# A change to a kernel

A Trainium2 kernel in raw Bass. Each change is traced through the code before it is run; then its result is given, and at the end why.

## The inputs

From the reference program:

~~~python
kernel_name = 'mk_audio_tower_d1_tok_audfeat1024_r4_93ba7c'
~~~

The reference program's inputs, by name, type and shape:

~~~text
x: float32 [32, 375, 256]
L0_tok_conv_w: float32 [256, 256, 2]
L0_tok_conv_b: float32 [256]
L0_tok_ln_gamma: float32 [256]
L0_tok_ln_beta: float32 [256]
L0_attn_W_q: float32 [256, 256]
L0_attn_W_k: float32 [256, 256]
L0_attn_W_v: float32 [256, 256]
L0_attn_W_o: float32 [256, 256]
L0_attn_W_down_kv: float32 [256, 64]
L0_attn_W_up_k: float32 [64, 256]
L0_attn_W_up_v: float32 [64, 256]
L0_ffn_gate_w: float32 [16, 256]
L0_ffn_Wg: float32 [16, 1024, 256]
L0_ffn_Wu: float32 [16, 1024, 256]
L0_ffn_Wd: float32 [16, 256, 1024]
L0_ffn_Sg: float32 [512, 256]
L0_ffn_Su: float32 [512, 256]
L0_ffn_Sd: float32 [256, 512]
~~~

## The kernel

This version passes the check below. Parts that the changes do not touch are left out, as marked.

~~~python
import numpy as np
import concourse.bass as bass
from concourse import mybir
from contextlib import ExitStack
F32, F16, I32 = mybir.dt.float32, mybir.dt.float16, mybir.dt.int32
ALU = mybir.AluOpType
ACT = mybir.ActivationFunctionType
AX = mybir.AxisListType
B, S, D = 32, 188, 256
HT = S // 2
TILES = 2 * B
T = B * S
NH, HD = 16, 16
E, CAP = 16, 2 * T // 16
FF, SF = 4 * D, 2 * D
DL = 64
ROW = D + E
WSCALE = 64.0
HSCALE = 4.0
EPS = 1e-5
RING = 4
CG = 4
CH = T // 8
NJ = CH // HT
SLOT_A, SLOT_B = 24, 32
SLOT_TILES = 6
GROUP = 4
# ... lines 28 to 38 stand in the diff
LEAD = 11
KR = 3 * HD
CW = 3 * 128
# ... lines 42 to 52 stand in the diff
W_SG = W_GATE + 2 * E
W_SU, W_SD = W_SG + 2 * SF, W_SG + 4 * SF
W_ALL = W_SD + 4 * D
class Chain:
    def __init__(self, eng, sem):
        self.eng, self.sem, self.base, self.n = eng, sem, 0, 0
    def link(self, ins):
        self.mark(ins)
        self.wait()
    def mark(self, ins):
        ins.then_inc(self.sem, 1)
        self.n += 1
    def wait(self):
        self.eng.wait_ge(self.sem, self.base + self.n)
    def enter(self, i, per):
        self.start, self.per, self.n = self.base + self.n, per, 0
        self.base = self.start + i * per
    def leave(self, trips):
        assert self.n == self.per, (self.n, self.per)
        self.base, self.n = self.start + trips * self.per, 0
def build(nc, x_t, conv_w, conv_b, gamma, beta, wq, wk_t, wv_t, wo, w_down, w_up_k, w_up_v, gate, s_g, s_u, s_d,
          e_g, e_u, e_d, const, select, blank, value_rows, out):
    xtab = nc.dram_tensor("token_table", (T, ROW), F32)
    sctab = nc.dram_tensor("score_table", (E, T), F32)
# ... lines 77 to 80 left out
    with ctx:
        def sb(name, shape, dt=F32):
            return ctx.enter_context(nc.sbuf_tensor(name, shape, dt))
        def sem(name):
            return ctx.enter_context(nc.semaphore(name))
        PSUM = ctx.enter_context(nc.psum_tensor("psum", [128, 8 * 512], F32))
        bank = [PSUM[:, 512 * i:512 * (i + 1)] for i in range(8)]
        C = sb("constants", [128, C_ALL])
        ident = C[:, C_ID:C_ID + 128]
        H = sb("hidden", [128, TILES, D])
        MV = sb("mean_var", [128, TILES, 2])
        RSTD = sb("rstd", [128, TILES, 1])
        WH = sb("weights_hi", [128, W_ALL], F16)
        WL = sb("weights_lo", [128, W_ALL], F16)
        ARENA = sb("arena", [128, 25000])
        class Place:
            def __init__(self, at=0):
                self.at = at
            def __call__(self, cols, dt=F32):
                words = cols if dt in (F32, I32) else (cols + 1) // 2
                v = ARENA[:, self.at:self.at + words]
                self.at += words
                assert self.at <= 25000, self.at
                return v if dt == F32 else v.bitcast(dt)
        at0 = Place()
        WS = at0(W_ALL)
# ... lines 107 to 123 left out
        at2.at = W_ALL
# ... lines 125 to 128 left out
        XF, QF, KF, VF = at2(2 * S), at2(2 * S), at2(2 * S), at2(2 * D)
# ... lines 130 to 140 left out
        at2.at = max(at2.at, at0.at)
        MT = [at2(S, F16) for _ in range(2)]
        V = [at2(3 * HP * 32) for _ in range(2)]
        at3 = Place()
# ... lines 145 to 173 stand in the diff
        XG = [at6(SLOT_TILES * ROW) for _ in range(2)]
        XGH, XGL = at6(2 * CAP, F16), at6(2 * CAP, F16)
        HEH, HEL = at6(8 * CAP, F16), at6(8 * CAP, F16)
# ... lines 177 to 232 left out
        def conv_groups(eng, body):
# ... lines 234 to 237 left out
                body(2 * i + 1, 1, 2)
            body(B // 2 - 2, 0, 3)
# ... lines 240 to 252 stand in the diff
        sh_out = [sem("sh_out0"), sem("sh_out1")]
# ... lines 254 to 260 stand in the diff
        idx_ready, xg_in, xg_set = sem("idx_ready"), [sem("xg_in0"), sem("xg_in1")], sem("xg_set")
        xgt_done, xgh_ready, xgl_ready = sem("xgt_done"), sem("xgh_ready"), sem("xgl_ready+2")
        egu_done, egel_ready, ehf_ready, ehh_ready, ehl_ready = (
            sem(n) for n in ("egu_done", "egel_ready", "ehf_ready+2", "ehh_ready", "ehl_ready+4"))
# ... lines 265 to 271 left out
        def slot_rows(m):
            return 128 if m < SLOT_TILES - 1 else CAP - 128 * (SLOT_TILES - 1)
        down_bank = (4, 5, 0, 1, 2, 3)
        def tokens(b):
# ... lines 276 to 290 stand in the diff
        @block.sync
        def _(sp):
            sp.dma_start(C[:, :], const).then_inc(const_in, 16)
            for dst, src in ((WKT, wk_t), (WVT, wv_t), (WDN, w_down)):
                sp.dma_start(dst.rearrange("p (c n) -> p c n", c=2), src.rearrange("(c p) n -> p c n", p=128)).then_inc(fold_in, 16)
# ... lines 296 to 298 left out
            for dst, src in ((BIAS, conv_b), (GAM, gamma), (BET, beta)):
                sp.dma_start(dst, src.rearrange("(a n) -> a n", a=1).broadcast_to((128, D))).then_inc(bias_in, 16)
# ... lines 301 to 325 left out
            def rows(dram, c, h2, low):
                return dram[c, low, :, :, :].rearrange("c (a h d) n -> h d (c a) n", h=2, d=HD)[h2]
            def read(blocks, dense, dram, c, lows, par, landed):
                for h2 in range(2):
                    for r in range(3):
# ... lines 331 to 333 left out
                        else:
                            dst = dense[par][p:p + HD, :].rearrange("p (a n) -> p a n", n=S)
# ... lines 336 to 341 left out
            def spread_halves(b, par):
# ... lines 343 to 366 left out
                if valid(c):
# ... lines 368 to 372 left out
                    for g in range(4):
                        sp.dma_start(RD[64 * (g % 2):64 * (g % 2) + 64, g // 2 * S:(g // 2 + 1) * S],
                                     heads[g].unsqueeze(1).broadcast_to((4, HD, S))).then_inc(rd_in, 16)
                write(k_dram, b + 3, KS2, kl_ready, k_out)
# ... lines 377 to 428 stand in the diff
                    hold(sp)
                    load(e, i)
            meet(sp)
        @block.gpsimd
        def _(pool):
# ... lines 434 to 488 left out
            meet(pool)
            def low_hidden(dst, f, hi, ready_in, count, ready):
# ... lines 491 to 519 stand in the diff
                hold(pool)
            def gather(par, m):
                n = slot_rows(m)
                nc.gpsimd.indirect_dma_start(
                    XG[par][0:n, m * ROW:(m + 1) * ROW], None, xtab[:, :],
                    bass.IndirectOffsetOnAxis(ap=IDXG[par][0:n, m:m + 1], axis=0)).then_inc(xg_in[par], 16)
# ... lines 526 to 560 left out
        def _(act):
            def copy(dst, src, scale=1.0):
                return nc.scalar.activation(dst, src, ACT.Copy, scale=scale)
# ... lines 564 to 622 left out
            def values(c, par):
# ... lines 624 to 629 left out
                for t, p0, n, q0, at, h2 in ((0, 0, 128, 0, 0, 0), (1, 64, 64, 0, 0, 1), (2, 0, 64, 64, 0, 1), (1, 0, TAIL, 0, D, 0), (2, 64, TAIL, 0, D, 1)):
                    src = VF[q0:q0 + n, at:at + D].rearrange("p (a h d) -> p a h d", h=2, d=HD)[:, :, h2, :]
                    dst = V[par][p0:p0 + n, :].rearrange("p (t a w) -> p t a w", t=3, w=32)[:, t, :, 0:HD]
# ... lines 633 to 670 left out
                    elif j == 7:
                        high(KS2[:, 0:2 * S], KF, b + 3, kf_ready, kh_ready, k_out)
# ... lines 673 to 678 stand in the diff
                copy(TOKH[:, k, :, at], turned_rows(b)).then_inc(rth_ready, 1)
            high_rows(0)
# ... lines 681 to 717 stand in the diff
                copy(WEH[par][:, c], WST[:, c], WSCALE).then_inc(wh_ready[i], 1)
            def high_tokens(e):
                for i in range(4):
                    act.wait_ge(xgt_done, 4 * e + i + 1)
                    c, t0, n = i % 2, 512 * (i // 2), (512, CAP - 512)[i // 2]
                    copy(XGH[:, c * CAP + t0:c * CAP + t0 + n], bank[6 + c][:, 0:n]).then_inc(xgh_ready, 1)
# ... lines 724 to 744 left out
        def _(dve):
# ... lines 746 to 751 left out
            for c in range(4):
                half = WS[:, W_CONV + 256 * c + 128 * (c % 2):W_CONV + 256 * c + 128 * (c % 2) + 128]
# ... lines 754 to 898 left out
            nc.vector.reciprocal(RSTD[0:HT, :, 0], SD2[0:HT, :]).then_inc(rstd2_done, 1)
            dve.wait_ge(rstd2_done, 1)
            def low_rows(b):
# ... lines 902 to 911 stand in the diff
                nc.vector.tensor_tensor(exps, logits, most.unsqueeze(3).broadcast_to((HT, 4, 4, E)), ALU.subtract).then_inc(lsub_done, 1)
# ... lines 913 to 927 stand in the diff
            find = Chain(dve, search)
            find.mark(nc.vector.tensor_copy(BITI, C[:, C_BIT:C_BIT + 32]))
            find.link(nc.vector.memset(THR, 0))
            def decide(r):
                dve.wait_ge(total_done, r + 1)
                find.link(nc.vector.tensor_scalar(GAIN, bank[7][:, 0:1], float(CAP), C[:, C_BIT + r:C_BIT + r + 1], ALU.is_ge, ALU.mult))
                find.link(nc.vector.tensor_tensor(THR, THR, GAIN, ALU.bitwise_or))
            def count(r):
                if r == 0:
# ... lines 937 to 945 stand in the diff
            def first_of_equal():
                dve.wait_ge(gt_total, 1)
                step.link(nc.vector.tensor_scalar(NEED, bank[6][:, 0:1], -1.0, float(CAP), ALU.mult, ALU.add))
# ... lines 949 to 959 left out
            def whole_slots():
# ... lines 961 to 963 left out
                step.wait()
                step.link(nc.vector.tensor_scalar(SAI[0:HT, :], SLI[0:HT, :], 5, None, ALU.arith_shift_right))
            def parts_of_slots():
# ... lines 967 to 1013 stand in the diff
                    ranks_of_hits()
                if s == done + 5:
                    slots_of_hits()
                if s == done + 6:
# ... lines 1018 to 1047 stand in the diff
                    dst = IDX[32 * i:32 * i + 32, :, :].rearrange("p (q k) m -> p q k m", k=QE)[:, :, ei]
                    nc.vector.tensor_copy(dst, src[:, :, :, i]).then_inc(idx_listed, 1)
            dve.sem_inc(xgl_ready, 2)
            dve.sem_inc(ehf_ready, 2)
            dve.sem_inc(eo_ready, 2)
            def low_expert(e, i, h, par):
                dve.wait_ge(wh_ready[i], 2 * e + h + 1)
                c = slice((2 * i + h) * 1024, (2 * i + h + 1) * 1024)
                nc.vector.scalar_tensor_tensor(WEL[par][:, c], WST[:, c], WSCALE, WEH[par][:, c],
                                               ALU.mult, ALU.subtract).then_inc(wl_ready[i], 1)
            def low_tokens(e, par, steps):
# ... lines 1059 to 1065 left out
                rows = XG[par].rearrange("p (m n) -> p m n", n=ROW)[:, :, bass.ds(D + e, 1)]
# ... lines 1067 to 1092 left out
        def _(pe):
# ... lines 1094 to 1245 left out
                    weigh(b, par, j)
                    job(b, par, j)
# ... lines 1248 to 1260 stand in the diff
                    n = 0
                    for c in range(2):
                        w = slice(w0 + c * SF + m * 128, w0 + c * SF + (m + 1) * 128)
# ... lines 1264 to 1269 stand in the diff
                if i + u == 0:
# ... lines 1271 to 1280 stand in the diff
                    x = slice(c * CHUNK + (2 * i + u) * HT, c * CHUNK + (2 * i + u + 1) * HT)
                    for a, w_ in split3(SHH[k % 2][:, x], SHL[k % 2][:, x], WH[:, w], WL[:, w]):
                        last = mm(bank[4 + i][0:HT, u * D:(u + 1) * D], a, w_, start=n == 0, stop=n == 11)
# ... lines 1284 to 1315 stand in the diff
            for s in range(STEPS):
                k, m = divmod(s, 4)
                if m == 0:
                    pe.wait_ge(rtl_ready, 2 * k + 2)
# ... lines 1320 to 1369 stand in the diff
                    pe.wait_ge(xg_set, 2)
                for i in steps:
# ... lines 1372 to 1378 left out
            def expert(e, par, first, last_):
# ... lines 1380 to 1400 left out
                for m in range(SLOT_TILES):
                    rows = slot_rows(m)
# ... lines 1403 to 1419 left out
def constants():
# ... lines 1421 to 1425 left out
    pos = np.arange(S)
    for t in range(3):
# ... lines 1428 to 1435 stand in the diff
    return c
def score_tables():
# ... lines 1438 to 1469 left out
~~~

## The check

Each version is built for the chip and then run in the instruction-level simulator with its race detector on. The run must end, and the outputs must be finite and agree with the reference within bounds. A version can fail by a data race, a semaphore race, a deadlock, NaN or inf, wrong values, a read of memory that it has not written, or a refusal by the build. The simulator fills memory that was never written with NaN and refuses most reads of bytes that still belong to an earlier tile.

## Change 1, to the kernel above

~~~diff
--- before.py
+++ after.py
@@ -28,11 +28,13 @@
 CHUNK = 2 * S
 KS = T // CHUNK
 STEPS = 4 * KS
-PREP = 15
-WHOLE = 5
+PREP = 8
+XRING = 6
 QUADS = 4
-FIRST = 23
+LOGITS = 8
+FIRST = 17
 ROUNDS = 30
+HOT = FIRST + ROUNDS + 8
 QE = 4
 QC = QE * 64
 HP = NH // 2
@@ -42,11 +44,11 @@
 HS = CW // 2
 TAIL = S - 128
 C_ID, C_ONES, C_LOW, C_DECAY = 0, 128, 256, 384
-C_TOK = C_DECAY + 3 * S
-C_BIT = C_TOK + 64
+C_VAL = C_DECAY + 3 * S
+C_BASE = C_VAL + 8
+C_BIT = C_BASE + 8
 C_EPS = C_BIT + 32
-C_ROW = C_EPS + 1
-C_EPS64 = C_ROW + 1
+C_EPS64 = C_EPS + 1
 C_ALL = C_EPS64 + 1
 W_CONV, W_Q, W_K, W_V, W_O = 0, 1024, 1536, 2048, 2560
 W_GATE = 3072
@@ -145,29 +147,31 @@
         TOKH, TOKL = (at3(2 * T, F16).rearrange("p (k c n) -> p k c n", k=KS, c=2) for _ in range(2))
         prep = at3.at
         XR = [at3(2 * D) for _ in range(RING)]
+        LT, SCT = ([Place(prep + (2 * i + j) * 2 * D)(CHUNK) for j in range(2)] for i in range(2))
         PSC = at3(TILES * E)
-        LT = at3(CHUNK)
-        SCT = [at3(2 * HT) for _ in range(2)]
-        LMAX, LSUM, LINV = at3(E), at3(E), at3(E)
+        SPARE = at3(256)
+        LMAX, LSUM, LINV = ([at3(E) for _ in range(2)] for _ in range(3))
         SD2 = at3(TILES)
-        B16, A16 = (Place(at3.at + i * CH)(8 * 128, F16) for i in range(2))
+        XR += [Place(at3.at + i * 2 * D)(2 * D) for i in range(2)]
+        A16, B16 = (Place(at3.at + i * CH)(8 * 128, F16) for i in range(2))
         SC8, HIT = at3(CH), at3(CH)
         BITI, THR, CAND, GAIN, COUNT = at3(32, I32), at3(1, I32), at3(1, I32), at3(1, I32), at3(1)
         CGT, CEQ, NEED, LASTC, OFF = at3(1), at3(1), at3(1), at3(1), at3(1)
-        I32T, ILOW = (Place(at3.at + i * CHUNK)(E // QE * SLOT_A) for i in range(2))
+        I32T = at3(E // QE * SLOT_A)
+        OFFSET = Place(at3.at)(2 * 8 * SLOT_A)
         SGEL, SHF = [at3(CHUNK) for _ in range(2)], [at3(CHUNK) for _ in range(RING)]
         SHH, SHL = ([at3(4 * CHUNK, F16) for _ in range(2)] for _ in range(2))
         SOUT = [at3(4 * D) for _ in range(2)]
         at5 = Place(prep)
         ONE, EQ, RANK = at5(CH), at5(CH), at5(CH)
-        SLI, TH16 = at5(8 * 128, I32), at5(8 * 128, F16)
+        SLI = at5(8 * 128, I32)
         SAI = Place(prep)(8 * 128, I32)
-        BO = [Place(i * 4096)(SLOT_B * QC, F16) for i in range(2)]
+        BO = [Place(i * T)(SLOT_B * QC, F16) for i in range(2)]
         HW = H[:, :, :].rearrange("p t n -> p (t n)")
-        AO = [HW[:, 9216:9216 + 24 * QC].bitcast(F16), Place(8192)(2 * 24 * QC, F16)]
+        AO = [HW[:, i * 12 * QC:(i + 1) * 12 * QC].bitcast(F16) for i in range(2)]
         IDX = sb("slot_tokens", [128, E, SLOT_TILES], I32)
-        WEH = [HW[:, i * 3072:(i + 1) * 3072].bitcast(F16) for i in range(2)]
-        WEL = [HW[:, 6144 + i * 3072:6144 + (i + 1) * 3072].bitcast(F16) for i in range(2)]
+        WEH = [HW[:, (1 - i) * 6144:(1 - i) * 6144 + 3072].bitcast(F16) for i in range(2)]
+        WEL = [HW[:, (1 - i) * 6144 + 3072:(2 - i) * 6144].bitcast(F16) for i in range(2)]
         EO = [HW[:, 12288 + i * 1536:12288 + (i + 1) * 1536] for i in range(2)]
         at6 = Place()
         WST = Place(25000 - 3 * 2048)(3 * 2048)
@@ -240,13 +244,13 @@
             body(B // 2 - 1, 1, 3)
         def hsplit(ap):
             return ap.rearrange("p (t n) -> p t n", t=2)
-        row_ready, row_out = [sem("row_ready0"), sem("row_ready1")], [sem(f"row_out{i}") for i in range(RING)]
+        row_ready, row_out = [sem("row_ready0"), sem("row_ready1")], [sem(f"row_out{i}") for i in range(XRING)]
         rt_done, rth_ready, rtl_ready = sem("rt_done"), sem("rth_ready"), sem("rtl_ready")
         lg_done, lt_ready, lb_done = sem("lg_done"), sem("lt_ready"), sem("lb_done")
         lmax_done, lsub_done, lexp_done = sem("lmax_done"), sem("lsub_done"), sem("lexp_done")
         lsum_done, score_ready, sct_done, sct_ready = sem("lsum_done"), sem("score_ready"), sem("sct_done"), sem("sct_ready")
         rstd2_in, rstd2_done = sem("sd_of_h1"), sem("rstd_of_h1")
-        score_out, sct_out = sem("score_out"), [sem("sct_out0"), sem("sct_out1")]
+        score_out, sct_out = sem("score_out"), sem("sct_out")
         sc8_in, gu_done, gel_ready, hf_ready, hh_ready, hl_ready = (
             sem(n) for n in ("sc8_in", "gu_done", "gel_ready", "hf_ready", "hh_ready", "hl_ready"))
         down_done, sh_added = sem("down_done"), sem("sh_added")
@@ -254,7 +258,7 @@
         search, count_ready, total_done = sem("search"), sem("count_ready"), sem("total_done")
         slots, gt_total, offs_done, slot_t_done, hot_ready, hot_used, hot_a, hot_row = (
             sem(n) for n in ("slots", "gt_total", "offs_done", "slot_t_done", "hot_ready", "hot_used", "hot_a", "hot_row"))
-        idx_done, idx_listed, ones_ready = sem("idx_done"), sem("idx_listed"), sem("ones_ready")
+        idx_listed, ones_ready = sem("idx_listed"), sem("ones_ready")
         w_in = [sem(f"w_in{i}") for i in range(3)]
         wh_ready = [sem(f"wh_ready{i}") for i in range(3)]
         wl_ready = [sem(f"wl_ready{i}") for i in range(3)]
@@ -276,15 +280,31 @@
             return b // 2, slice(b % 2 * S, b % 2 * S + S)
         def turned_rows(b):
             return bank[6 + b % 2][:, 0:2 * S].rearrange("p (c n) -> p c n", c=2)
+        def on_pool(b):
+            return b % 8 in (1, 3, 6)
+        def rows_ready(eng, b):
+            pooled = on_pool(b)
+            eng.wait_ge(row_ready[pooled], sum(on_pool(a) == pooled for a in range(b + 1)))
         def normal_rows(eng, tensor_scalar, b):
-            if b >= RING:
-                eng.wait_ge(rt_done, b - RING + 1)
-                eng.wait_ge(row_out[b % RING], 16 * (b // RING))
+            if b >= XRING:
+                eng.wait_ge(rt_done, b - XRING + 1)
+                eng.wait_ge(row_out[b % XRING], 32 * (b // XRING))
             for qt in range(2):
                 t = 2 * b + qt
-                last = tensor_scalar(XR[b % RING][0:HT, qt * D:(qt + 1) * D], H[0:HT, t, :], MV[0:HT, t, 0:1],
+                last = tensor_scalar(XR[b % XRING][0:HT, qt * D:(qt + 1) * D], H[0:HT, t, :], MV[0:HT, t, 0:1],
                                      RSTD[0:HT, t, :], ALU.subtract, ALU.mult)
-            last.then_inc(row_ready[b % 2], 1)
+            last.then_inc(row_ready[on_pool(b)], 1)
+        def row_batches(s, pooled):
+            return [b for b in range(XRING + 4 * s, min(XRING + 4 * s + 4, B)) if on_pool(b) == pooled]
+        def turned_batches(s, late):
+            first = 4 * s + 2 + 2 * late
+            return range(first, min(first + 2, B))
+        def in_two(eng, dst, src, landed):
+            for rows in (slice(0, 80), slice(80, HT)):
+                eng.dma_start(dst[rows], src[rows]).then_inc(landed, 16)
+        def row_slots_out(eng, slots_):
+            for i in slots_:
+                eng.wait_ge(row_out[i], 32 * len(range(i, B, XRING)))
         passed = sem("waits_passed")
         def hold(eng):
             eng.sem_inc(passed, 1)
@@ -377,52 +397,51 @@
             batches(sp, spread_halves)
             meet(sp)
             def rows_out(b):
-                sp.wait_ge(row_ready[b % 2], b // 2 + 1)
-                sp.dma_start(xtab[b * S:(b + 1) * S, 0:D].rearrange("(t p) n -> p t n", p=HT),
-                             XR[b % RING][0:HT, :].rearrange("p (t n) -> p t n", t=2)).then_inc(row_out[b % RING], 16)
+                rows_ready(sp, b)
+                in_two(sp, xtab[b * S:(b + 1) * S, 0:D].rearrange("(t p) n -> p t n", p=HT),
+                       XR[b % XRING][0:HT, :].rearrange("p (t n) -> p t n", t=2), row_out[b % XRING])
             def scores_out(q):
                 sp.wait_ge(score_ready, q + 1)
-                sp.dma_start(xtab[q * 16 * HT:(q + 1) * 16 * HT, D:ROW].rearrange("(t p) n -> p t n", p=HT),
-                             PSC[0:HT, q * 16 * E:(q + 1) * 16 * E].rearrange("p (t n) -> p t n", n=E)).then_inc(score_out, 16)
-            def turned_scores_out(q):
-                sp.wait_ge(sct_ready, q + 1)
-                for h in range(2):
-                    sp.dma_start(sctab[:, (2 * q + h) * CH:(2 * q + h + 1) * CH].rearrange("e (t n) -> t e n", n=HT),
-                                 SCT[q % 2][:, h * HT:(h + 1) * HT]).then_inc(sct_out[q % 2], 16)
+                in_two(sp, xtab[q * 16 * HT:(q + 1) * 16 * HT, D:ROW].rearrange("(t p) n -> p t n", p=HT),
+                       PSC[0:HT, q * 16 * E:(q + 1) * 16 * E].rearrange("p (t n) -> p t n", n=E), score_out)
+            def turned_scores_out(q2):
+                sp.wait_ge(sct_ready, q2 + 1)
+                for h in range(4):
+                    sp.dma_start(sctab[:, (4 * q2 + h) * CH:(4 * q2 + h + 1) * CH].rearrange("e (t n) -> t e n", n=HT),
+                                 SCT[q2][:, h * HT:(h + 1) * HT]).then_inc(sct_out, 16)
             def chunk_out(k):
                 sp.wait_ge(sh_added, 2 * k + 2)
-                sp.dma_start(out[k * CHUNK:(k + 1) * CHUNK, :].rearrange("(t p) n -> p t n", p=HT),
-                             SOUT[k % 2][0:HT, :].rearrange("p (t n) -> p t n", t=4)).then_inc(sh_out[k % 2], 16)
-            for b in range(RING):
+                in_two(sp, out[k * CHUNK:(k + 1) * CHUNK, :].rearrange("(t p) n -> p t n", p=HT),
+                       SOUT[k % 2][0:HT, :].rearrange("p (t n) -> p t n", t=4), sh_out[k % 2])
+            for b in range(XRING):
                 rows_out(b)
             for s in range(STEPS):
                 k, m = divmod(s, 4)
-                if RING + 2 * s < B:
-                    rows_out(RING + 2 * s)
-                    rows_out(RING + 2 * s + 1)
-                if m == 2 and 1 <= k <= QUADS:
-                    scores_out(k - 1)
-                if m == 0 and 2 <= k <= QUADS + 1:
-                    turned_scores_out(k - 2)
-                if s == 4 * QUADS + 4:
-                    for par in range(2):
-                        sp.wait_ge(sct_out[par], 32 * QUADS // 2)
+                for b in range(XRING + 4 * s, min(XRING + 4 * s + 4, B)):
+                    rows_out(b)
+                if s == LOGITS + 5:
+                    turned_scores_out(0)
+                if s == LOGITS + 6:
+                    turned_scores_out(1)
+                    sp.wait_ge(sct_out, 64 * 2)
+                    row_slots_out(sp, (4, 5))
                     sp.dma_start(SC8, sctab[:, :].rearrange("e (c n) -> (e c) n", c=8)).then_inc(sc8_in, 16)
-                if m == 3 and 1 <= k <= WHOLE:
-                    chunk_out(k - 1)
-                if m == 2 and k >= WHOLE + 2:
+                    for q in range(QUADS):
+                        scores_out(q)
+                if m == 2 and k >= 2:
                     chunk_out(k - 2)
             for k in range(KS - 2, KS):
                 chunk_out(k)
+            sp.wait_ge(down_done, STEPS)
             def load(e, i):
                 src = (e_g, e_u, e_d)[i]
                 sp.dma_start(WST[:, i * 2048:(i + 1) * 2048], src[e, :, :]).then_inc(w_in[i], 16)
-            sp.wait_ge(down_done, STEPS)
             load(0, 0)
             for par in range(2):
-                sp.wait_ge(sh_out[par], 16 * (KS // 2))
+                sp.wait_ge(sh_out[par], 32 * (KS // 2))
             load(0, 1)
             load(0, 2)
+            sp.wait_ge(xg_in[0], 16 * SLOT_TILES)
             with sp.Fori(1, E) as e:
                 for i in range(3):
                     sp.wait_ge(wl_ready[i], 2 * e)
@@ -491,29 +510,29 @@
                 pool.wait_ge(ready_in, count)
                 nc.gpsimd.tensor_tensor(dst, f, hi, ALU.subtract).then_inc(ready, 1)
             pool.wait_ge(rstd2_done, 1)
-            normal_rows(pool, nc.gpsimd.tensor_scalar, 1)
-            normal_rows(pool, nc.gpsimd.tensor_scalar, 3)
+            for b in range(XRING):
+                if on_pool(b):
+                    normal_rows(pool, nc.gpsimd.tensor_scalar, b)
             for s in range(STEPS):
                 k, m = divmod(s, 4)
-                if RING + 2 * s < B:
-                    normal_rows(pool, nc.gpsimd.tensor_scalar, RING + 2 * s + 1)
+                for b in row_batches(s, True):
+                    normal_rows(pool, nc.gpsimd.tensor_scalar, b)
                 c = slice(m * CHUNK, (m + 1) * CHUNK)
                 low_hidden(SHL[k % 2][:, c], SHF[m], SHH[k % 2][:, c], hh_ready, s + 1, hl_ready)
                 if s == FIRST:
                     pool.wait_ge(rt_done, B)
-                    for i in range(RING):
-                        pool.wait_ge(row_out[i], 16 * (B // RING))
-                    pool.wait_ge(score_out, 16 * QUADS)
-                    for par in range(2):
-                        pool.wait_ge(sct_out[par], 32 * QUADS // 2)
+                    row_slots_out(pool, range(XRING))
+                    pool.wait_ge(score_out, 32 * QUADS)
+                    pool.wait_ge(sct_out, 64 * 2)
                     nc.gpsimd.memset(ONE, 1.0).then_inc(ones_ready, 1)
-            pool.sem_inc(ehl_ready, RING)
-            pool.wait_ge(idx_listed, 16)
+            pool.wait_ge(hot_used, 3)
             for par in range(2):
                 nc.gpsimd.memset(XG[par][96:128, (SLOT_TILES - 1) * ROW:], 0.0).then_inc(xg_set, 1)
             for par in range(2):
-                pool.wait_ge(sh_out[par], 16 * (KS // 2))
+                pool.wait_ge(sh_out[par], 32 * (KS // 2))
+            pool.sem_inc(ehl_ready, RING)
             pool.wait_ge(xg_set, 2)
+            pool.wait_ge(idx_listed, 16)
             def list_slots(place, e, par, count):
                 nc.gpsimd.tensor_copy(place[par], IDX[:, e, :]).then_inc(idx_ready, 1)
                 pool.wait_ge(idx_ready, count)
@@ -673,6 +692,12 @@
             batches(act, batch)
             meet(act)
             nc.scalar.activation(SD2[0:HT, :], MV[0:HT, :, 1], ACT.Sqrt, bias=C[0:HT, C_EPS:C_EPS + 1]).then_inc(rstd2_in, 1)
+            def values_of_slots(q, half):
+                act.wait_ge(hot_a, q + 1)
+                ao = AO[q % 2][0:HT, :].rearrange("p (a j w) -> p a j w", a=SLOT_A, j=NJ)
+                for j in range(4 * half, 4 * half + 4):
+                    last = copy(ao[:, :, j], ao[:, :, j], C[0:HT, C_VAL + j:C_VAL + j + 1])
+                last.then_inc(hot_row, 1)
             def high_rows(b):
                 act.wait_ge(rt_done, b + 1)
                 k, at = tokens(b)
@@ -681,37 +706,43 @@
             high_rows(1)
             for s in range(STEPS):
                 k, m = divmod(s, 4)
+                for b in turned_batches(s, 0):
+                    high_rows(b)
                 act.wait_ge(gu_done, s + 1)
                 if s >= 2:
                     act.wait_ge(hf_ready, s - 1)
                 nc.scalar.activation(SGEL[s % 2], bank[2 * (s % 2)][:, 0:CHUNK], ACT.Gelu, scale=1.0 / WSCALE).then_inc(gel_ready, 1)
-                if s < PREP:
-                    high_rows(2 * s + 2)
-                if m == 1 and 1 <= k <= QUADS:
-                    act.wait_ge(lsub_done, k)
-                    v = PSC[0:HT, (k - 1) * 16 * E:k * 16 * E]
-                    nc.scalar.activation(v, v, ACT.Exp, scale=1.0 / WSCALE).then_inc(lexp_done, 1)
+                if s in (LOGITS + 2, LOGITS + 4):
+                    for q in range(s - LOGITS - 2, s - LOGITS):
+                        act.wait_ge(lsub_done, q + 1)
+                        v = PSC[0:HT, q * 16 * E:(q + 1) * 16 * E]
+                        nc.scalar.activation(v, v, ACT.Exp, scale=1.0 / WSCALE).then_inc(lexp_done, 1)
                 act.wait_ge(hf_ready, s + 1)
                 if m == 0 and k >= 2:
                     act.wait_ge(down_done, 4 * k - 4)
                 copy(SHH[k % 2][:, m * CHUNK:(m + 1) * CHUNK], SHF[m]).then_inc(hh_ready, 1)
-                if s < PREP:
-                    high_rows(2 * s + 3)
-                if m == 3 and 1 <= k <= QUADS:
-                    act.wait_ge(sct_done, k)
-                    if k >= 3:
-                        act.wait_ge(sct_out[(k - 1) % 2], 32 * ((k - 1) // 2))
-                    copy(SCT[(k - 1) % 2], bank[5][:, 0:2 * HT]).then_inc(sct_ready, 1)
-                if m == 3 and k < QUADS:
-                    act.wait_ge(lg_done, k + 1)
-                    if k >= 1:
-                        act.wait_ge(lb_done, k)
-                    copy(LT, bank[4][:, 0:CHUNK]).then_inc(lt_ready, 1)
+                for b in turned_batches(s, 1):
+                    high_rows(b)
+                if s in (LOGITS, LOGITS + 2):
+                    for i in range(2):
+                        q = s - LOGITS + i
+                        act.wait_ge(lg_done, q + 1)
+                        if s == LOGITS:
+                            row_slots_out(act, (i,))
+                        else:
+                            act.wait_ge(lb_done, 2)
+                        copy(LT[i], bank[6 + i][:, 0:CHUNK]).then_inc(lt_ready, 1)
+                if s in (LOGITS + 4, LOGITS + 5):
+                    i = s - LOGITS - 4
+                    act.wait_ge(sct_done, i + 1)
+                    row_slots_out(act, (2 + i,))
+                    copy(SCT[i], bank[6 + i][:, 0:4 * HT]).then_inc(sct_ready, 1)
+                if s in (HOT + 4, HOT + 5):
+                    values_of_slots(0, s - HOT - 4)
             for q in range(E // QE):
-                rows = AO[q % 2][0:HT, SLOT_A * QC:2 * SLOT_A * QC]
-                act.wait_ge(hot_ready, q + 1)
-                copy(rows, rows, C[0:HT, C_ROW:C_ROW + 1]).then_inc(hot_row, 1)
-            act.wait_ge(sh_added, 2 * KS)
+                for half in range(2):
+                    if q > 0:
+                        values_of_slots(q, half)
             def high_weights(e, i, h, par):
                 act.wait_ge(w_in[i], 16 * e + 16)
                 c = slice((2 * i + h) * 1024, (2 * i + h + 1) * 1024)
@@ -902,10 +933,10 @@
                 dve.wait_ge(rth_ready, b + 1)
                 k, at = tokens(b)
                 nc.vector.tensor_tensor(TOKL[:, k, :, at], turned_rows(b), TOKH[:, k, :, at], ALU.subtract).then_inc(rtl_ready, 1)
-            def logits_less_max(q):
+            def logits_less_max(q, i):
                 dve.wait_ge(lb_done, q + 1)
-                logits = bank[5][0:HT, :].rearrange("p (j g w) -> p j g w", j=4, g=4)[:, :, :, 0:E]
-                most = LMAX[0:HT, :].rearrange("p (j g) -> p j g", j=4)
+                logits = bank[6 + i][0:HT, :].rearrange("p (j g w) -> p j g w", j=4, g=4)[:, :, :, 0:E]
+                most = LMAX[q % 2][0:HT, :].rearrange("p (j g) -> p j g", j=4)
                 exps = PSC[0:HT, q * 16 * E:(q + 1) * 16 * E].rearrange("p (g j e) -> p j g e", g=4, j=4)
                 nc.vector.tensor_reduce(most, logits, AX.X, ALU.max).then_inc(lmax_done, 1)
                 dve.wait_ge(lmax_done, q + 1)
@@ -913,15 +944,15 @@
             def scores_of(q):
                 exps = PSC[0:HT, q * 16 * E:(q + 1) * 16 * E].rearrange("p (t n) -> p t n", n=E)
                 dve.wait_ge(lexp_done, q + 1)
-                nc.vector.tensor_reduce(LSUM[0:HT, :], exps, AX.X, ALU.add).then_inc(lsum_done, 1)
+                nc.vector.tensor_reduce(LSUM[q % 2][0:HT, :], exps, AX.X, ALU.add).then_inc(lsum_done, 1)
                 dve.wait_ge(lsum_done, 2 * q + 1)
-                nc.vector.reciprocal(LINV[0:HT, :], LSUM[0:HT, :]).then_inc(lsum_done, 1)
+                nc.vector.reciprocal(LINV[q % 2][0:HT, :], LSUM[q % 2][0:HT, :]).then_inc(lsum_done, 1)
                 dve.wait_ge(lsum_done, 2 * q + 2)
-                nc.vector.tensor_tensor(exps, exps, LINV[0:HT, :].unsqueeze(2).broadcast_to((HT, 16, E)), ALU.mult).then_inc(score_ready, 1)
+                nc.vector.tensor_tensor(exps, exps, LINV[q % 2][0:HT, :].unsqueeze(2).broadcast_to((HT, 16, E)), ALU.mult).then_inc(score_ready, 1)
             def down_out(k, i):
                 dve.wait_ge(down_done, 4 * k + 2 * i + 2)
                 if i == 0 and k >= 2:
-                    dve.wait_ge(sh_out[k % 2], 16 * (k // 2))
+                    dve.wait_ge(sh_out[k % 2], 32 * (k // 2))
                 nc.vector.scalar_tensor_tensor(
                     SOUT[k % 2][0:HT, i * 2 * D:(i + 1) * 2 * D], bank[4 + i][0:HT, :], 1.0 / (WSCALE * HSCALE),
                     H[0:HT, 4 * k + 2 * i:4 * k + 2 * i + 2, :].rearrange("p t n -> p (t n)"), ALU.mult, ALU.add).then_inc(sh_added, 1)
@@ -937,9 +968,35 @@
                     dve.wait_ge(sc8_in, 16)
                 find.link(nc.vector.tensor_tensor(CAND, THR, BITI[:, r:r + 1], ALU.bitwise_or))
                 nc.vector.tensor_scalar(HIT, SC8, CAND.bitcast(F32), None, ALU.is_ge, ALU.add, accum_out=COUNT).then_inc(count_ready, 1)
+            def quarter(v, q):
+                return v[0:HT, :].rearrange("p (j w) -> p j w", j=NJ)[:, :, q * 8 * QE:(q + 1) * 8 * QE]
+            def hot_part(n):
+                q, part = divmod(n, 4)
+                bo = BO[q % 2][0:HT, :].rearrange("p (b j w) -> p b j w", b=SLOT_B, j=NJ)
+                ao = AO[q % 2][0:HT, :].rearrange("p (a j w) -> p a j w", a=SLOT_A, j=NJ)
+                if part == 0 and q >= 2:
+                    dve.wait_ge(hot_used, q - 1)
+                if part < 2:
+                    for b_ in range(16 * part, 16 * part + 16):
+                        nc.vector.tensor_scalar(bo[:, b_], quarter(B16, q), float(b_), None, ALU.is_equal)
+                else:
+                    for a_ in range(12 * (part - 2), 12 * (part - 1)):
+                        last = nc.vector.tensor_scalar(ao[:, a_], quarter(A16, q), float(a_), None, ALU.is_equal)
+                    if part == 3:
+                        last.then_inc(hot_a, 1)
+            def tokens_of_slots(half):
+                dve.wait_ge(hot_used, 2 * half + 2)
+                found = bank[6 + half][:, 0:2 * 8 * SLOT_A].rearrange("p (q c a) -> p q c a", q=2, c=8)
+                offset = OFFSET.rearrange("p (q c a) -> p q c a", q=2, c=8)
+                base = C[:, C_BASE:C_BASE + 8].unsqueeze(2).broadcast_to((128, 8, SLOT_A))
+                for i in range(2):
+                    step.mark(nc.vector.scalar_tensor_tensor(offset[:, i], found[:, i], 0.0, base, ALU.is_gt, ALU.mult))
+                step.wait()
+                step.link(nc.vector.tensor_tensor(offset, offset, found, ALU.add))
+                both = I32T.rearrange("p (q a) -> p q a", q=4)[:, 2 * half:2 * half + 2]
+                step.link(nc.vector.tensor_reduce(both, offset.rearrange("p q c a -> p q a c"), AX.X, ALU.add))
             step = Chain(dve, slots)
             thr = THR.bitcast(F32)
-            tok = C[0:HT, C_TOK:C_TOK + 64].rearrange("p (j c) -> p j c", c=8)
             def above_threshold():
                 step.mark(nc.vector.tensor_scalar(HIT, SC8, thr, None, ALU.is_gt, ALU.add, accum_out=CGT))
                 step.link(nc.vector.tensor_scalar(EQ, SC8, thr, None, ALU.is_equal, ALU.add, accum_out=CEQ))
@@ -967,47 +1024,48 @@
                 step.mark(nc.vector.tensor_copy(A16[0:HT, :], SAI[0:HT, :]))
                 step.link(nc.vector.tensor_scalar(SLI[0:HT, :], SLI[0:HT, :], 31, None, ALU.bitwise_and))
                 step.link(nc.vector.tensor_copy(B16[0:HT, :], SLI[0:HT, :]))
-            normal_rows(dve, nc.vector.tensor_scalar, 0)
-            normal_rows(dve, nc.vector.tensor_scalar, 2)
-            low_rows(0)
-            low_rows(1)
+            for b in range(XRING):
+                if not on_pool(b):
+                    normal_rows(dve, nc.vector.tensor_scalar, b)
+                if b == 2:
+                    low_rows(0)
+                    low_rows(1)
             done = FIRST + ROUNDS
             for s in range(STEPS):
                 k, m = divmod(s, 4)
+                for b in turned_batches(s, 0):
+                    low_rows(b)
                 dve.wait_ge(gel_ready, s + 1)
                 if s >= RING:
                     dve.wait_ge(hl_ready, s - RING + 1)
                 nc.vector.scalar_tensor_tensor(SHF[m], bank[2 * (s % 2) + 1][:, 0:CHUNK], HSCALE / WSCALE, SGEL[s % 2],
                                                ALU.mult, ALU.mult).then_inc(hf_ready, 1)
-                if s < PREP:
-                    low_rows(2 * s + 2)
-                if RING + 2 * s < B:
-                    normal_rows(dve, nc.vector.tensor_scalar, RING + 2 * s)
-                if s < PREP:
-                    low_rows(2 * s + 3)
+                for b in row_batches(s, False)[:1]:
+                    normal_rows(dve, nc.vector.tensor_scalar, b)
+                for b in turned_batches(s, 1):
+                    low_rows(b)
+                for b in row_batches(s, False)[1:]:
+                    normal_rows(dve, nc.vector.tensor_scalar, b)
                 if FIRST < s <= done:
                     decide(s - FIRST - 1)
                 if FIRST <= s < done:
                     count(s - FIRST)
-                if m == 2 and 1 <= k <= WHOLE:
+                if m == 3 and k >= 1:
                     down_out(k - 1, 0)
-                    down_out(k - 1, 1)
-                if m == 3 and k > WHOLE:
-                    down_out(k - 1, 0)
-                if m == 1 and k > WHOLE + 1:
+                if m == 1 and k >= 2:
                     down_out(k - 2, 1)
-                if m == 0 and 1 <= k <= QUADS:
-                    logits_less_max(k - 1)
-                if m == 1 and 1 <= k <= QUADS:
-                    scores_of(k - 1)
+                if s in (LOGITS + 1, LOGITS + 3):
+                    for i in range(2):
+                        logits_less_max(s - LOGITS - 1 + i, i)
+                if s in (LOGITS + 2, LOGITS + 4):
+                    for i in range(2):
+                        scores_of(s - LOGITS - 2 + i)
                 if s == done:
                     dve.wait_ge(ones_ready, 1)
-                    step.mark(nc.vector.tensor_copy(TH16[0:HT, :].rearrange("p (j e c) -> p j e c", e=E, c=8),
-                                                    tok.unsqueeze(2).broadcast_to((HT, NJ, E, 8))))
                 if s == done + 1:
                     above_threshold()
                 if s == done + 2:
-                    step.link(nc.vector.tensor_tensor_scan(RANK, ONE, EQ, 0.0, ALU.mult, ALU.add))
+                    step.mark(nc.vector.tensor_tensor_scan(RANK, ONE, EQ, 0.0, ALU.mult, ALU.add))
                 if s == done + 3:
                     first_of_equal()
                 if s == done + 4:
@@ -1018,30 +1076,17 @@
                     whole_slots()
                 if s == done + 7:
                     parts_of_slots()
+                if s >= HOT:
+                    hot_part(s - HOT)
             down_out(KS - 2, 1)
+            for n in range(STEPS - HOT, STEPS - HOT + 2):
+                hot_part(n)
             down_out(KS - 1, 0)
             down_out(KS - 1, 1)
-            def quarter(v, q):
-                return v[0:HT, :].rearrange("p (j w) -> p j w", j=NJ)[:, :, q * 8 * QE:(q + 1) * 8 * QE]
-            for q in range(E // QE):
-                par = q % 2
-                if q >= 2:
-                    dve.wait_ge(hot_used, q - 1)
-                bo = BO[par][0:HT, :].rearrange("p (b j w) -> p b j w", b=SLOT_B, j=NJ)
-                ao = AO[par][0:HT, :].rearrange("p (h a j w) -> p h a j w", h=2, a=SLOT_A, j=NJ)
-                for b_ in range(SLOT_B):
-                    last = nc.vector.tensor_scalar(bo[:, b_], quarter(B16, q), float(b_), None, ALU.is_equal)
-                for a_ in range(SLOT_A):
-                    last = nc.vector.tensor_scalar(ao[:, 1, a_], quarter(A16, q), float(a_), None, ALU.is_equal)
-                last.then_inc(hot_a, 1)
-                dve.wait_ge(hot_a, q + 1)
-                nc.vector.tensor_tensor(ao[:, 0], ao[:, 1], quarter(TH16, q).unsqueeze(1).broadcast_to((HT, SLOT_A, NJ, 8 * QE)),
-                                        ALU.mult).then_inc(hot_ready, 1)
-            dve.wait_ge(idx_done, 2)
-            found = bank[0][:, 0:E // QE * 2 * SLOT_A].rearrange("p (q h a) -> p q h a", h=2, a=SLOT_A)
-            low_ = ILOW.rearrange("p (q a) -> p q a", a=SLOT_A)
-            step.link(nc.vector.tensor_copy(low_, found[:, :, 1]))
-            step.link(nc.vector.scalar_tensor_tensor(I32T.rearrange("p (q a) -> p q a", a=SLOT_A), found[:, :, 0], float(HT), low_, ALU.mult, ALU.add))
+            for n in range(STEPS - HOT + 2, 4 * E // QE):
+                hot_part(n)
+            for half in range(2):
+                tokens_of_slots(half)
             for ei in range(QE):
                 src = I32T[32 * ei:32 * ei + SLOT_B, :].rearrange("p (q m i) -> p q m i", m=SLOT_TILES, i=4)
                 for i in range(4):
@@ -1248,13 +1293,13 @@
             batches(pe, batch)
             meet(pe)
             def turn_rows(b):
-                pe.wait_ge(row_ready[b % 2], b // 2 + 1)
+                rows_ready(pe, b)
                 if b >= 2:
                     pe.wait_ge(rtl_ready, b - 1)
                 for c in range(2):
                     for qt in range(2):
                         last = nc.tensor.transpose(bank[6 + b % 2][:, c * S + qt * HT:c * S + (qt + 1) * HT],
-                                                   XR[b % RING][0:HT, qt * D + c * 128:qt * D + (c + 1) * 128], ident[0:HT, 0:HT])
+                                                   XR[b % XRING][0:HT, qt * D + c * 128:qt * D + (c + 1) * 128], ident[0:HT, 0:HT])
                 last.then_inc(rt_done, 1)
             def gate_up(k, m):
                 for i, w0 in enumerate((W_SG, W_SU)):
@@ -1264,6 +1309,9 @@
                         for w_, a in split3(WH[:, w], WL[:, w], TOKH[:, k, c, :], TOKL[:, k, c, :]):
                             last = mm(bank[2 * (m % 2) + i][:, 0:CHUNK], w_, a, start=n == 0, stop=n == 5)
                             n += 1
+                    if i == 0:
+                        for b in turned_batches(4 * k + m, 0):
+                            turn_rows(b)
                 last.then_inc(gu_done, 1)
             def down(n_):
                 k, i, u = n_ // 4, n_ // 2 % 2, n_ % 2
@@ -1271,10 +1319,6 @@
                     pe.wait_ge(hl_ready, 4 * k + 4)
                 if u == 0 and k >= 1:
                     pe.wait_ge(sh_added, 2 * k + i - 1)
-                if u == 0 and i == 1 and k < QUADS:
-                    pe.wait_ge(lsub_done, k + 1)
-                if u == 0 and i == 1 and k == QUADS:
-                    pe.wait_ge(sct_ready, QUADS)
                 n = 0
                 for c in range(4):
                     w = slice(W_SD + c * D, W_SD + (c + 1) * D)
@@ -1284,32 +1328,41 @@
                         n += 1
                 last.then_inc(down_done, 1)
             def turned_logits(q):
-                pe.wait_ge(rtl_ready, 8 * q + 8)
-                if q >= 1:
-                    pe.wait_ge(sh_added, 2 * q - 1)
+                pe.wait_ge(rtl_ready, B)
+                pe.wait_ge(lsub_done, q // 2 * 2)
                 n = 0
                 for c in range(2):
                     w = slice(W_GATE + c * E, W_GATE + c * E + 32)
                     for low_w, low_x in ((False, False), (True, False), (False, True)):
                         for g in range(4):
-                            last = mm(bank[4][32 * g:32 * g + 32, 0:CHUNK], (WL if low_w else WH)[:, w],
+                            last = mm(bank[6 + q % 2][32 * g:32 * g + 32, 0:CHUNK], (WL if low_w else WH)[:, w],
                                       (TOKL if low_x else TOKH)[:, 4 * q + g, c, :], start=n == 0, stop=n == 5)
                         n += 1
                 last.then_inc(lg_done, 1)
             def logits_back(q):
                 pe.wait_ge(lt_ready, q + 1)
-                if q >= 1:
-                    pe.wait_ge(sct_ready, q)
                 for j in range(4):
-                    last = nc.tensor.transpose(bank[5][0:HT, j * 128:(j + 1) * 128], LT[:, j * HT:(j + 1) * HT], ident)
+                    last = nc.tensor.transpose(bank[6 + q % 2][0:HT, j * 128:(j + 1) * 128], LT[q % 2][:, j * HT:(j + 1) * HT], ident)
                 last.then_inc(lb_done, 1)
-            def turn_scores(q):
-                pe.wait_ge(score_ready, q + 1)
-                pe.wait_ge(sh_added, 2 * q + 2)
-                for h in range(2):
-                    at = (2 * q + h) * 8 * E
-                    last = nc.tensor.transpose(bank[5][:, h * HT:(h + 1) * HT], PSC[0:HT, at:at + 8 * E], ident[0:HT, 0:HT])
+            def turn_scores(i):
+                pe.wait_ge(score_ready, 2 * i + 2)
+                pe.wait_ge(lsub_done, i + 3)
+                for h in range(4):
+                    at = (4 * i + h) * 8 * E
+                    last = nc.tensor.transpose(bank[6 + i][:, h * HT:(h + 1) * HT], PSC[0:HT, at:at + 8 * E], ident[0:HT, 0:HT])
                 last.then_inc(sct_done, 1)
+            def hot_quarter(q):
+                pe.wait_ge(hot_row, 2 * q + 2)
+                bo = BO[q % 2][0:HT, :].rearrange("p (b w) -> p b w", b=SLOT_B)
+                ao = AO[q % 2][0:HT, :].rearrange("p (a w) -> p a w", a=SLOT_A)
+                for c in range(8):
+                    to = slice(q % 2 * 8 * SLOT_A + c * SLOT_A, q % 2 * 8 * SLOT_A + (c + 1) * SLOT_A)
+                    for j in range(NJ):
+                        for ei in range(QE):
+                            col = j * 8 * QE + ei * 8 + c
+                            last = mm(bank[6 + q // 2][32 * ei:32 * ei + 32, to], bo[:, :, col], ao[:, :, col],
+                                      start=j == 0, stop=j == NJ - 1)
+                last.then_inc(hot_used, 1)
             turn_rows(0)
             turn_rows(1)
             done = FIRST + ROUNDS
@@ -1320,50 +1373,39 @@
                 if s >= 2:
                     pe.wait_ge(hf_ready, s - 1)
                 gate_up(k, m)
-                if s < PREP:
-                    turn_rows(2 * s + 2)
-                    turn_rows(2 * s + 3)
-                if m == 0 and 1 <= k <= QUADS:
-                    logits_back(k - 1)
-                if m == 3 and 1 <= k <= QUADS:
-                    turn_scores(k - 1)
-                if m == 3 and k < QUADS:
-                    turned_logits(k)
-                if m == 1 and 1 <= k <= WHOLE:
-                    for i in range(4):
-                        down(4 * k - 4 + i)
-                if s >= 4 * WHOLE + 5:
+                for b in turned_batches(s, 1):
+                    turn_rows(b)
+                if s in (LOGITS, LOGITS + 2):
+                    for i in range(2):
+                        turned_logits(s - LOGITS + i)
+                if s in (LOGITS + 1, LOGITS + 3):
+                    for i in range(2):
+                        logits_back(s - LOGITS - 1 + i)
+                if s in (LOGITS + 4, LOGITS + 5):
+                    turn_scores(s - LOGITS - 4)
+                if s >= 5:
                     down(s - 5)
                 if FIRST < s <= done:
                     pe.wait_ge(count_ready, s - FIRST)
                     mm(bank[7][:, 0:1], C[:, C_ONES:C_ONES + 128], COUNT, start=True, stop=True).then_inc(total_done, 1)
                 if s == done + 2:
-                    pe.wait_ge(slots, 3)
+                    pe.wait_ge(slots, 2)
                     mm(bank[6][:, 0:1], C[:, C_ONES:C_ONES + 128], CGT, start=True, stop=True)
                     mm(bank[6][:, 1:2], C[:, C_LOW:C_LOW + 128], CEQ, start=True, stop=True).then_inc(gt_total, 1)
                 if s == done + 5:
-                    pe.wait_ge(slots, 10)
+                    pe.wait_ge(slots, 9)
                     mm(bank[7][:, 0:1], C[:, C_LOW:C_LOW + 128], LASTC, start=True, stop=True).then_inc(offs_done, 1)
                 if s == done + 6:
-                    pe.wait_ge(slots, 13)
+                    pe.wait_ge(slots, 12)
                     for j in range(NJ):
                         last = nc.tensor.transpose(bank[6 + j // 4][0:HT, (j % 4) * 128:(j % 4 + 1) * 128], RANK[:, j * HT:(j + 1) * HT], ident)
                     last.then_inc(slot_t_done, 1)
+                if s == HOT + 7:
+                    hot_quarter(0)
             for n_ in range(STEPS - 5, STEPS):
                 down(n_)
-            for q in range(E // QE):
-                par = q % 2
-                pe.wait_ge(hot_row, q + 1)
-                bo = BO[par][0:HT, :].rearrange("p (b w) -> p b w", b=SLOT_B)
-                ao = AO[par][0:HT, :].rearrange("p (ha w) -> p ha w", ha=2 * SLOT_A)
-                for j in range(NJ):
-                    for c in range(8):
-                        for ei in range(QE):
-                            col = j * 8 * QE + ei * 8 + c
-                            last = mm(bank[0][32 * ei:32 * ei + 32, q * 2 * SLOT_A:(q + 1) * 2 * SLOT_A], bo[:, :, col], ao[:, :, col],
-                                      start=j + c == 0, stop=j + c == NJ + 6)
-                last.then_inc(hot_used, 1)
-            pe.drain().then_inc(idx_done, 2)
+            for q in range(1, E // QE):
+                hot_quarter(q)
             def token_transposes(e, par, steps):
                 if 0 in steps:
                     pe.wait_ge(xg_in[par], 48 * e + 96 - 48 * par)
@@ -1428,8 +1470,8 @@
         at = t * 128 + p
         decay = np.exp(-0.01 * np.abs(at[:, None] % HS - pos[None])) / 16 / WSCALE ** 2
         c[:, C_DECAY + t * S:C_DECAY + (t + 1) * S] = np.where(at[:, None] % HS < S, decay, 0.0)
-    c[:, C_TOK:C_TOK + 64] = (np.arange(8)[None] * NJ + np.arange(NJ)[:, None]).reshape(64)
-    c[:, C_ROW] = p
+    c[:, C_VAL:C_VAL + 8] = p[:, None] + 1 + HT * np.arange(NJ)[None]
+    c[:, C_BASE:C_BASE + 8] = CH * np.arange(8)[None] - 1
     c[:, C_BIT:C_BIT + 32] = 2.0 ** np.maximum(29 - np.arange(32), 0)
     c[:, C_EPS] = EPS
     c[:, C_EPS64] = EPS * WSCALE ** 2
~~~

### Trace

1. The hunks in order.
   - Constants: LOGITS=8, FIRST=17, HOT=55, XRING=6; C_VAL and C_BASE replace C_TOK and C_ROW.
   - Arena: LT and SCT lie on XR[0..3], XR[4..5] lie under SC8/HIT, A16 and B16 swap, and OFFSET lies on SGEL. BO, AO, WEH and WEL move.
   - Semaphores: row_out has six entries, sct_out becomes one, idx_done goes.
   - Helpers: `on_pool`, `rows_ready`, `in_two` and the batch lists.
   - sync: 32 per split DMA, a later scores_out, and a new wait on `xg_in[0]`.
   - gpsimd: new row lists, and memsets after `hot_used` 3.
   - scalar: `values_of_slots`, LT/SCT at steps 8 to 13, and the final `sh_added` wait removed.
   - vector: `hot_part`, `tokens_of_slots`, a new down_out schedule.
   - tensor: turns inside gate_up, logits in banks 6/7, `hot_quarter`.
   - constants(): the new columns.

2. Row ring. Step s produces batches 4s+6..4s+9 and turns 4s+2..4s+5.
   - s=0: PE turns 2,3 inside gate_up and 4,5 after it. Batches 0..5 are made beforehand: pool 1,3; vector 0,2,4,5.
   - turn_rows(4) needs rtl_ready 3, which is low_rows(2), early in vector step 0. That needs ACT's high_rows(2), placed ahead of its gu_done wait. No cycle.
   - s=3: vector makes 18,20,21. Batch 18 needs rt_done 13 (turned by step 2). Batch 20 needs 15, so batch 14, turned inside gate_up 3.
   - s=6: batches 30,31. At s=7 the early turns are 30,31 and the late range is empty.
   - Could `row_out` be met half-way? The wait is 32*(b//6), and batch b's own DMAs follow b's row_ready, so only the full earlier total meets it.

3. Logits. s=8: `turned_logits` 0,1 wait `rtl_ready` 32, so banks 6/7 have been read.
   - ACT writes LT[0], LT[1] at prep+0 and prep+512 after `row_slots_out(act, (i,))` (XR DMAs read) and lg_done (PE transposes finished earlier).
   - s=9: logits_back, then the vector subtract. s=10: logits 2,3 need lsub_done 2; LT is reused after lb_done 2.
   - turn_scores(0) waits score_ready 2 and lsub_done 3, so bank 6 is free; turn_scores(1) waits 4 and 4. PSC columns for i=0 are 0..511, quads 0 and 1.
   - SCT[i] waits for slot 2+i. Each SCT has 376 columns, inside a 512-word slot.
   - sct_out totals 2*64=128, as waited.

4. SC8 sits at a..a+752 and HIT at a+752..a+1504; XR[4], XR[5] span a..a+1024. The sync queue waits sct_out 128 and row slots 4,5 before the SC8 DMA. HIT is first written after `sc8_in`. BITI begins at a+1504, clear of XR[5]. ONE is written only after pool waits all row slots, score_out 128 and sct_out 128. EQ and RANK follow `ones_ready`. SLI ends at prep+3280, inside SPARE's end of prep+3328.

5. Arena sum: TOKH and TOKL end at 12032, SPARE at 15360, HIT at 17024, I32T at 17161, SGEL at 17913, SHF at 19417, SHH/SHL at 22425, SOUT at 24473. In bytes that is 97892 against 100000. It fits, and is 352 words less than before.

6. Shared expert. down(s-5) starts at s=5 with hl_ready 4.
   - down(4) at s=9 needs sh_added 1, which is down_out(0,0) at s=7. down(6) at s=11 needs 2, from s=9.
   - At the end, down(60) needs 29, down_out(14,0) at s=63. down(62) needs 30, down_out(14,1), traced before hot_part(9).
   - ACT at s=4k needs down_done 4k-4; PE issues down(4k-5) in that same step, right after gate_up.
   - chunk_out(k-2) at 4k+2 follows down_out(k-2,1) at 4k+1. Counts of 32 agree.

7. Slot counts. Without the TH16 mark, above_threshold brings slots to 2. The scan became a mark, so does anything read RANK unfinished? The next `step.link` in first_of_equal waits for the total that includes it. PE's 3, 10, 13 became 2, 9, 12, consistent with one fewer increment.

8. Hot parts. n=0 runs at s=55.
   - BO[0] is words 0..4096 (TOKH chunks 0..10); BO[1] is 6016..10112 (TOKL chunks 0..10). gel_ready 56 means gate_up through chunk 13 is finished with them.
   - AO[0] and AO[1] are H tiles 0..11 and 12..23, whose down_outs ended long before.
   - ACT scales quarter 0 at s=59,60 after hot_a 1 (s=58). PE runs hot_quarter(0) at s=62 on hot_row 2.
   - Does hot_part(8) at s=63 deadlock on hot_used 1? Its producer precedes PE's step 63 and needs only ACT's step 60. It closes.
   - n=12 waits hot_used 2, produced after PE's last down and ACT's quarter 1, on hot_a 2 from n=7. PE's last downs need only down_out(14,1), which is issued earlier. No circle.

9. Values. AO holds p+1+94j, at most 752, exact in f16. Each matmul writes 24 columns at q%2*192+24c, starting at j=0 and stopping at j=7. Another c's start clears bits over the whole bank and quadrant; the Trainium skill (PSUM) says data is kept, and the earlier c group is complete. No two groups are open at once in a quadrant. Two quarters use 384 columns, within one bank.
   - `tokens_of_slots` adds 752c-1 where found is positive, giving 752c+94j+p, then sums over c. Empty slots give 0. All 128 partitions are written by four 32-row outputs.
   - Is the drain's removal harmful? The Trainium skill (TensorE) says matmuls complete in program order, so hot_used on the last one suffices. Half 0 reads bank 6 while PE may write bank 7: different banks.
   - OFFSET lies on SGEL; vector has waited down_done 64, which follows hf_ready 64.
   - Operands: at most one PSUM input each, fp32, `base` a broadcast of SBUF constants.

10. Expert overlays. WEH[0]/WEL[0] now lie on H words 6144..12288 (chunks 6..11). ACT lost its sh_added wait. Is H still being read? w_in needs down_done 64, and down(62) needed sh_added 30, so chunks 0..14 are read. Chunk 15 begins at 15360, beyond EO[1]'s end.
   - WEH[1]/WEL[1] lie on AO[0]/AO[1]. Expert 1's weights load after `xg_in[0]` 96, hence after idx_listed 16, hence hot_used 4. The calls that choose par are left out.
   - XG's memset covers partitions 96..127 after hot_used 3, BO[0]'s last use; gathers follow idx_listed. The gathers do not depend on the loads that sync is holding, so no hang.
   - xg_in[0] reaches 96 from six gathers of 16, and PE's own wait for e=0 is 96.

11. Weighing. No fault has been found. The riskiest new access is the weights of the odd experts over AO while the slot matmuls may run; `sp.wait_ge(xg_in[0], 16 * SLOT_TILES)` closes it. Next is the BO write over token tables, closed by gel_ready. What remains is in lines left out (the use of par, and the rest of at6). The forecast is a pass.

Verdict before the run: it passes the check (chance of passing: 82 in 100).

### Result

The version passed the check. It also gave the right result on a Trainium2 chip.

## Why change 1 passed

A near version failed with a data race:

~~~text
PsumBankConflict: PSUM bank conflict (core 0): DVE READ(psum) and the earlier PE WRITE(psum) both use PSUM bank 6, partitions 0-31, and nothing orders them: the earlier instruction is PE instruction #6442 and engine DVE is only synchronized with PE instructions through #6410.
Prior Instruction I-8794 :  PE Matmult out=[dt.float32@psum_set+3354:[[4096, 128], [1, 94]]] in=[dt.float32@constants_set:[[998, 94], [1, 94]], dt.float32@arena_set+14464:[[25000, 94], [1, 128]]] start_tensor_calc=True stop_tensor_calc=True is_transpose=True tile_size=(128, 128) tile_position=(0, 0)  update:S[sct_done]++1
[cut]
~~~

From that version to this one:

~~~diff
--- before.py
+++ after.py
@@ -158,6 +158,6 @@
         BITI, THR, CAND, GAIN, COUNT = at3(32, I32), at3(1, I32), at3(1, I32), at3(1, I32), at3(1)
         CGT, CEQ, NEED, LASTC, OFF = at3(1), at3(1), at3(1), at3(1), at3(1)
+        I32T = at3(E // QE * SLOT_A)
         OFFSET = Place(at3.at)(2 * 8 * SLOT_A)
-        I32T = at3(E // QE * SLOT_A)
         SGEL, SHF = [at3(CHUNK) for _ in range(2)], [at3(CHUNK) for _ in range(RING)]
         SHH, SHL = ([at3(4 * CHUNK, F16) for _ in range(2)] for _ in range(2))
@@ -1347,4 +1347,5 @@
             def turn_scores(i):
                 pe.wait_ge(score_ready, 2 * i + 2)
+                pe.wait_ge(lsub_done, i + 3)
                 for h in range(4):
                     at = (4 * i + h) * 8 * E
~~~

The tightest place is the reuse of bank 6 by `turn_scores(0)`. Quads 0 and 2 share that bank, and the vector engine reads quad 2's logits there in `logits_less_max(2, 0)` at step 11. PE writes the turned scores of quads 0 and 1 into it at step 12. `pe.wait_ge(score_ready, 2 * i + 2)` asks only for 2, which `scores_of(1)` reaches at step 10, before that read. `gate_up`'s wait at step 12, hf_ready 11, also comes from vector step 10.

`pe.wait_ge(lsub_done, i + 3)` closes the gap: lsub_done 3 comes from quad 2's subtract. For i=1 it adds nothing, since score_ready 4 already follows lsub_done 4.

The near version lacks this line. Its message names PE's transpose with `S[sct_done]++1` at psum 3354, which is 6*512+3*94, reading arena 14464, which is PSC's 14080 plus 384: `turn_scores(0)`, h=3. The DVE read is not named; likely it is `logits_less_max(2, 0)`.

The rule is the message's and the Trainium skill's (PSUM): two engines on one bank and quadrant need an order. The old kernel had it because `turn_scores(q)` waited not only for the scores of the same q but also for `sh_added` 2q+2, which comes from `down_out(q, 1)`, the last read of bank 5 before it. The other near difference, OFFSET laid over I32T, is not in this message; its effect was not run.

The trace in hindsight. The forecast was right. Step 3 decided it: "turn_scores(0) waits score_ready 2 and lsub_done 3, so bank 6 is free". Step 11 ranked the AO overlay as riskiest, although the near run broke at bank 6.

Step 6 is false in "right after gate_up": at step 8 both `turned_logits` calls, and at step 12 `turn_scores(0)`, stand between `gate_up` and `down(s - 5)`. Their waits are met by vector steps 7, 10 and 11, so no cycle follows.

Step 8 is false in "need only down_out(14,1)": `down(60)` also waits for hl_ready 64 and for sh_added 29.

The later slot counts in step 7 and the use of par in step 10 rest on left-out lines; the pass settles them for the simulator, and the separate chip run gave the right result.

To carry over. When a change moves several stages onto alternating PSUM banks, find the last reader of the bank's latest contents before each overwrite, and check that the writer's wait counts that reader's step rather than an earlier batch's.
